# A change to a kernel

A Trainium2 kernel in raw Bass. Each change is traced through the code before it is run; then its result is given, and at the end why.

## The inputs

From the reference program:

~~~python
kernel_name = 'mk_flamingo_gated_d2_seqx_r8_b63ef2'
~~~

The reference program's inputs, by name, type and shape:

~~~text
x: float32 [8, 256, 256]
ctx_2048: float32 [8, 64, 256]
g_xattn: float32 [2]
g_ffn: float32 [2]
L0_xattn_Wq: float32 [256, 256]
L0_xattn_Wg: float32 [256, 256]
L0_xattn_bg: float32 [256]
L0_xattn_Wkv: float32 [512, 256]
L0_xattn_Wo: float32 [256, 256]
L0_ffn_router_w: float32 [8, 256]
L0_ffn_w_gate: float32 [8, 256, 176]
L0_ffn_w_up: float32 [8, 256, 176]
L0_ffn_w_down: float32 [8, 176, 256]
L0_ffn_sw_gate: float32 [256, 704]
L0_ffn_sw_up: float32 [256, 704]
L0_ffn_sw_down: float32 [704, 256]
L0_ffn_shared_gate_w: float32 [256]
L1_xattn_Wq: float32 [256, 256]
L1_xattn_bq: float32 [256]
L1_xattn_Wkv: float32 [256, 512]
L1_xattn_bkv: float32 [512]
L1_xattn_Wp: float32 [256, 256]
L1_xattn_bp: float32 [256]
L1_ffn_router_w: float32 [16, 256]
L1_ffn_gate_w: float32 [16, 176, 256]
L1_ffn_up_w: float32 [16, 176, 256]
L1_ffn_down_w: float32 [16, 256, 176]
L1_ffn_shared_gate_w: float32 [704, 256]
L1_ffn_shared_up_w: float32 [704, 256]
L1_ffn_shared_down_w: float32 [256, 704]
L1_ffn_se_gate_w: float32 [1, 256]
~~~

## The kernel

This version passes the check below. Parts that the changes do not touch are left out, as marked.

~~~python
from contextlib import ExitStack
import concourse.bass as bass
from concourse import mybir
F32 = mybir.dt.float32
F16 = mybir.dt.float16
I32 = mybir.dt.int32
U32 = mybir.dt.uint32
ACT = mybir.ActivationFunctionType
ALU = mybir.AluOpType
AX = mybir.AxisListType.X
P = 128
D = 256
# ... lines 13 to 23 left out
def gated_flamingo(nc, a, out):
# ... lines 25 to 40 left out
    TOPK = (2, 4)
    NG = tuple(((T * TOPK[l] + E[l] * (P - 1)) // P + 1) // 2 for l in range(2))
# ... lines 43 to 47 left out
    with ExitStack() as ctx:
# ... lines 49 to 158 left out
        def at_least(eng, s, base, n):
            if isinstance(base, int) and base + n <= 0:
                return
            assert isinstance(base, int) or n > 0, "a wait on a register's value has to be positive"
            if isinstance(s, Count):
                s, n = s.sem, n + s.start
            if isinstance(base, int):
                if base + n > 0:
                    eng.wait_ge(s, base + n)
            else:
                eng.wait_ge(s, base + n)
# ... lines 170 to 194 left out
        def stats(*tiles):
            nc.vector.drain()
            for n, t in enumerate(tiles):
                nc.vector.bn_stats(bst[:, n, :], x_sb[:, t, :])
            nc.vector.drain()
            for n, t in enumerate(tiles):
# ... lines 201 to 206 left out
        def mm3(out_, lhs, rhs, more=False, begun=False):
            for c in range(C):
                for n, (i, j) in enumerate(HL):
# ... lines 210 to 240 left out
        r_rows = both("r_rows", TOPK[0])
# ... lines 242 to 267 left out
        CR = (4, 4)
        e_ld = list(zip(*(both(f"e_ld{u}", 32 * len(range(u, NG[0], XR))) for u in range(XR))))
        e_st = list(zip(*(both(f"e_st{u}", 16 * len(range(u, NG[0], 2))) for u in range(2))))
        c_ld = list(zip(*(both(f"c_ld{r}", 16 * TOPK[0] * len(range(r, NT, CR[0]))) for r in range(max(CR)))))
# ... lines 272 to 275 left out
        onehot_c = [w0_as_f32.bitcast(F16)[:, 0:TOPK[l] * NT * NS[l]].rearrange("p (k j t) -> p k j t", k=TOPK[l], t=NT)
# ... lines 277 to 283 left out
        rows_at = ([xnf_flat[:, r * 2 * D:(r + 1) * 2 * D] for r in range(CR[0])],
# ... lines 285 to 294 left out
        LIST_STEP = tuple(CHOICES + k + 4 for k in TOPK)
# ... lines 296 to 325 left out
        def list_pe(pe, l, k):
# ... lines 327 to 330 left out
            if k == TOPK[l] - 1:
# ... lines 332 to 373 left out
        def best_dve(dve, l):
            n, k_ = E[l], TOPK[l]
# ... lines 376 to 393 left out
        def best_slots(dve, l):
            n, k_ = E[l], TOPK[l]
# ... lines 396 to 451 left out
        def slots_dve(dve, l):
            k_ = TOPK[l]
# ... lines 454 to 478 left out
        def list_dve(dve, l):
            k_, n = TOPK[l], NS[l]
# ... lines 481 to 497 left out
            nc.vector.tensor_scalar(past_i[:, :, :], past_f[:, :, :], 0.0, 16.0, ALU.max, ALU.mult).then_inc(past_ready, 1)
        def route_part_dve(dve, l, s):
            k_ = TOPK[l]
            if s < CHOICES:
                best_dve(dve, l)
            elif s == CHOICES:
                weights_dve(dve, l)
            elif s == CHOICES + 1:
                bases_dve(dve, l)
            elif s == CHOICES + 2:
                slots_dve(dve, l)
            elif CHOICES + 3 <= s < CHOICES + 3 + k_:
                rows_dve(dve, l, s - CHOICES - 3)
            elif s == LIST_STEP[l] - 1:
                tiles_dve(dve, l)
            elif s == LIST_STEP[l]:
                list_dve(dve, l)
        def route_part_pe(pe, l, s):
            k_ = TOPK[l]
            if s == CHOICES + 1:
                counts_pe(pe, l)
            elif s == CHOICES + 3:
                tiles_pe(pe, l)
            elif CHOICES + 4 <= s < CHOICES + 4 + k_:
                list_pe(pe, l, s - CHOICES - 4)
        def table_dma(sp, l):
            for j in range(NT // 2):
                at_least(sp, r_xn[l], 0, j + 1)
                at_least(sp, r_xd[l], 0, j + 1)
                sp.dma_start(token_rows(xw[l], 2 * j, 2, slice(0, D)), xnf[:, 2 * j:2 * j + 2, :]).then_inc(stored[l].sem, 16)
            at_least(sp, r_wd[l], 0, 1)
            for i in range(2):
                t = i * NT // 2
                sp.dma_start(token_rows(xw[l], t, NT // 2, slice(D, PK[l])), ex[:, t:t + NT // 2, 0:E[l]])\
                    .then_inc(wstored[l].sem, 16)
        def zero_fill(sp, l):
            sp.dma_start(xw[l][T // 2:T // 2 + P, :], zero[:, 0:PK[l]]).then_inc(zeroed[l], 16)
        ZERO_PARTS = 16
        def zero_slots(sp, n):
            tiles = NS[1] // ZERO_PARTS
            sp.dma_start(ys[1][n * tiles * P:(n + 1) * tiles * P, :].rearrange("(n p) d -> n p d", p=P),
                         xw[1][T // 2:T // 2 + P, 0:D].unsqueeze(0).broadcast_to([tiles, P, D])).then_inc(table_zeroed, 16)
        def rows_dma(sp, l):
            for g in range(NG[l]):
                at_least(sp, e_y[l], 0, g + 1)
                sp.dma_start(ys[l][2 * g * P:(2 * g + 2) * P, :].rearrange("(n p) d -> p n d", p=P),
                             yb[g % 2].rearrange("p (n d) -> p n d", n=2)).then_inc(e_st[l][g % 2].sem, 16)
                if l == 0 and g % 3 == 1 and g // 3 < LOOP_ITEMS:
                    load_item(sp, FIRST_ITEMS + 4 + g // 3)
        def out_dma(sp):
            for t in range(NT):
                at_least(sp, c_used[1], 0, t + 1)
                at_least(sp, s_accr[1], 0, t // 4 + 1)
                sp.dma_start(out.rearrange("(t p) d -> t p d", p=P)[t], x_sb[:, t, :]).then_inc(out_done, 16)
        def ffn_pool(pl, l):
            def gather(g):
                at_least(pl, e_h[l], 0, g + 1 - XR)
                for n in range(2):
                    nc.gpsimd.indirect_dma_start(xg[l][:, 2 * (g % XR) + n, :], None, xw[l][:, :],
                                                 bass.IndirectOffsetOnAxis(ap=ids[:, 2 * g + n:2 * g + n + 1], axis=0))\
                        .then_inc(e_ld[l][g % XR].sem, 16)
            if l == 0:
                split_items(pl, 0, FIRST_ITEMS)
            at_least(pl, r_ids[l], 0, 1)
            at_least(pl, stored[l], 0, 16 * (NT // 2))
            at_least(pl, wstored[l], 0, 32)
            pl.wait_ge(zeroed[l], 16)
            for g in range(NG[l]):
                gather(g)
                n = g - 2
                if l == 0 and n >= 0 and n // 3 < LOOP_ITEMS:
                    split_part(pl, FIRST_ITEMS + n // 3, n % 3)
        def needed_rows(pl, end):
            at_least(pl, r_place[1], 0, 1)
            pl.wait_ge(past_ready, 1)
            past = [nc.gpsimd.value_load(past_i[0:1, u, end:end + 1], min_val=0, max_val=8 * NG[1] - 16) for u in range(2)]
            for u in range(2):
                at_least(pl, e_st[1][u], past[u], 16)
                nc.gpsimd.tensor_tensor(past_seen[:, u, end:end + 1], mhalf[0:1, 0:1], mhalf[0:1, 0:1], ALU.add)
        def stored_rows(pl, l):
# ... lines 578 to 587 stand in the diff
        def shared_sums(l, s):
            return 6 if l == 1 and s // KSH % 2 else 4
        def sums_ahead(l):
            return 2 if l == 1 else 1
        def ffn_pe(pe, l):
            def shared_gate_up(s):
                u, k, b = s % 2, s % KSH, s // KSH
                at_least(pe, s_h[l], 0, s - 1)
                for h in range(2 if k < SFULL else 1):
                    last = mm3(PS[:, 2 * u + h, :], lambda i, c: sgu[:, i, c, (2 * k + h) * P:(2 * k + h + 1) * P],
                               lambda j, c: xnT[:, j, c, b * 512:(b + 1) * 512])
                last.then_inc(s_gu[l].sem, 1)
            def shared_down(s):
                k, v = s % KSH, s % HR
                r = P if k < SFULL else SREM
                at_least(pe, s_hl[l], 0, s + 1)
                if k == 0:
                    at_least(pe, s_accr[l], 0, s // KSH + 1 - sums_ahead(l))
                first = shared_sums(l, s)
                for i in range(4):
                    for n, (h, j) in enumerate(HL):
                        last = nc.tensor.matmul(PS[:, first + i // 2, i % 2 * D:(i % 2 + 1) * D],
                                                wkh[0:r, HR * h + v, i * P:(i + 1) * P],
                                                sdn[0:r, j, k, :], start=(k == 0 and n == 0 and i % 2 == 0),
                                                stop=(k == KSH - 1 and n == 2), skip_group_check=True)
                last.then_inc(s_d[l].sem, 1)
            at_least(pe, r_lgc[l], 0, NT // 2)
            pe.wait_ge(shared_ready[l], 1)
            for s in range(FIRST_STEPS[l]):
                route_part_pe(pe, l, s)
                if s < HALF:
                    shared_gate_up(s)
                if 2 <= s < HALF + 2:
                    shared_down(s - 2)
            pe.wait_ge(experts_ready[l], 1)
            at_least(pe, r_tiles[l], 0, 1)
            at_least(pe, s_h[l], 0, HALF)
            at_least(pe, s_accr[l], 0, HALF // KSH)
            at_least(pe, r_ids[l], 0, 1)
            def transposes(base, s):
                at_least(pe, e_ld[l][s % XR], base * 8, 32 * (s // XR + 1))
                for n in range(2):
                    for c in range(C):
                        last = nc.tensor.transpose(PS[:, 4 + s % 2, (2 * n + c) * P:(2 * n + c + 1) * P],
                                                   xg[l][:, 2 * (s % XR) + n, c * P:(c + 1) * P], idf[:, :])
                last.then_inc(e_xT[l].sem, 1)
            def experts(base, s):
                j = slice(2 * (base + s), 2 * (base + s) + 2) if isinstance(base, int) else bass.ds(base * 2 + 2 * s, 2)
                return nc.values_load_multi_w_load_instructions(
                    texp[0:1, j], [mybir.EngineType.PE], min_val=0, max_val=E[l] - 1,
                    skip_runtime_bounds_check_because="the table's entries are clamped to E - 1 where it is written")[1]
            def group(base, s):
                u = s % 2
                if inside(base, s, 0, NG[l] - 1):
                    transposes(base, s + 1)
                if inside(base, s, 0, NG[l]):
                    e = experts(base, s)
                    at_least(pe, e_xl[l], base, s + 1)
                    for n in range(2):
                        last = mm3(PS[:, 2 * u + n, 0:EG], lambda i, c: wkh[:, 2 * u + i, (2 * n + c) * P:(2 * n + c + 1) * P],
                                   lambda h, c: GU[l][:, bass.ds(e[n], 1), h, c, :].rearrange("p o n -> p (o n)"))
                    last.then_inc(e_gu[l].sem, 1)
                at_least(pe, e_hl[l], base, s - 1)
                if inside(base, s, 1, NG[l] + 1):
                    at_least(pe, e_h[l], base, s)
                    for n in range(2):
                        for c in range(C):
                            last = nc.tensor.transpose(PS[0:EC, 6, (2 * n + c) * P:(2 * n + c + 1) * P],
                                                       wk1[:, 3 - u, n * EI + c * EC:n * EI + (c + 1) * EC], idf[:, :])
                    last.then_inc(e_hT[l].sem, 1)
                if inside(base, s, 2, NG[l] + 2):
                    e = experts(base, s - 2)
                    at_least(pe, e_y[l], base, s - 2)
                    for n in range(2):
                        last = mm3(PS[:, 7, n * D:(n + 1) * D],
                                   lambda i, c: wkh[0:EC, 4 + 2 * u + i, (2 * n + c) * P:(2 * n + c + 1) * P],
                                   lambda h, c: DN[l][:, bass.ds(e[n], 1), h, c, :].rearrange("p o n -> p (o n)"))
                    last.then_inc(e_d[l].sem, 1)
            transposes(0, 0)
            steps(pe, NG[l] + 2, XR, XR, 3, group)
# ... lines 668 to 723 left out
        def ffn_dve(dve, l):
# ... lines 725 to 734 left out
            def combine(t):
                r = t % CR[l]
                at_least(dve, c_ld[l][r], 0, 16 * TOPK[l] * (t // CR[l] + 1))
# ... lines 738 to 914 left out
        def keys_pe_products(pe, j):
            if j > 0:
                pe.wait_ge(p_kf, j)
            for t in (2 * j, 2 * j + 1):
                bank = PS[:, 7, t % 2 * D:(t % 2 + 1) * D]
                for c in range(C):
                    for n, (i, h) in enumerate(HL):
# ... lines 922 to 1038 left out
        def rows_step(s):
            G = 1 if s == 2 else s // GSTEPS + 2 if s % GSTEPS == GSTEPS - 1 else None
            return G if G is not None and G < GROUPS else None
# ... lines 1042 to 1046 left out
        def attn1_pe(pe):
# ... lines 1048 to 1095 left out
            for s in range(STEPS):
# ... lines 1097 to 1108 left out
                if G is not None:
                    queries_pe(pe, G)
                for j in range(2):
                    G = query_step(s, 4 + j)
                    if G is not None:
                        query_products(pe, G, j)
                    G = query_step(s, 10 + 2 * j)
                    if G is not None:
                        query_transposes(pe, 2 * G + j)
                o = output_step(s, 13, 4)
                if o is not None:
                    output_transposes(o)
                for j in range(2):
                    o = output_step(s, 15 + j, 6)
                    if o is not None:
                        project(o, j)
            meet(pe, 3)
        def attn1_act(act):
# ... lines 1127 to 1145 left out
            for s in range(STEPS):
# ... lines 1147 to 1157 left out
                if G is not None:
                    queries_act(act, G)
                for j in range(2):
                    G = query_step(s, 11 + 2 * j)
                    if G is not None:
                        query_copies(act, 2 * G + j)
                o = output_step(s, 14, 4)
                if o is not None:
                    output_high(o)
            meet(act, 3)
        def attn1_dve(dve, combine):
# ... lines 1169 to 1195 left out
            for s in range(STEPS):
                t, pair = s // PAIRS, s % PAIRS
                G = query_step(s, 5)
                if G is not None:
                    queries_low(dve, G)
                o = output_step(s, 16, 5)
                if o is not None:
                    output_low(o)
                o = output_step(s, 18, 7)
                if o is not None:
# ... lines 1206 to 1221 left out
                if G is not None:
                    query_fractions(dve, G)
                o = output_step(s, 18, 8)
                if o is not None:
# ... lines 1226 to 1275 left out
        def split_turn(s):
            free = [r for r in range(NQ) if rows_step(r) is None and all(query_step(r, j) is None for j in (7, 8, 9, 10))]
# ... lines 1278 to 1307 left out
        def _(sp):
# ... lines 1309 to 1315 left out
            for n, name in enumerate(("bq", "bk", "bp")):
# ... lines 1317 to 1363 left out
        def split_on_pool(pl, slot, seen, cols, hi, lo, rows=P):
# ... lines 1365 to 1447 left out
        def ahead_pool(pl, inverse_deviation):
            stored_rows(pl, 0)
            for t in range(0, 4):
                gather_rows(pl, 0, t)
            split_items(pl, LATER_ITEMS, LATER_ITEMS + 1)
            for t in range(4, 7):
                gather_rows(pl, 0, t)
            inverse_deviation(2, 0, EARLY)
            for t in range(7, 9):
                gather_rows(pl, 0, t)
            pl.wait_ge(nm_ready, 2)
            queries(pl, 0)
            for t in range(9, 14):
                gather_rows(pl, 0, t)
# ... lines 1462 to 1464 left out
            for t in range(14, NT):
                gather_rows(pl, 0, t)
            split_items(pl, LATER_ITEMS + 1, BEFORE_KEYS)
        def attn1_pool(pl, inverse_deviation):
# ... lines 1469 to 1471 left out
                    nc.gpsimd.tensor_scalar(h_e[s % NE][:, h], h_e[s % NE][:, h], 255.0, MAGIC + RB_BITS,
                                            ALU.mult, ALU.add).then_inc(h_int, 1)
            for s in range(NQ):
                integers(s)
                if s == 3:
                    inverse_deviation(3, EARLY, NT)
                n, part = split_turn(s)
                if part == 0:
                    split_scaled(pl, n)
                if part == 1:
                    split_low(pl, n)
                G = rows_step(s)
                if G is not None:
                    if 2 * G == EARLY:
                        pl.wait_ge(nm_ready, 3)
                    queries(pl, G)
                for j in range(2):
                    G = query_step(s, 7 + 2 * j)
                    if G is not None:
                        query_integers(pl, 2 * G + j)
                    G = query_step(s, 8 + 2 * j)
                    if G is not None:
                        query_parts(pl, 2 * G + j)
        @block.gpsimd
        def _(pl):
            nc.gpsimd.memset(zero[:, :], 0.0).then_inc(const_ready, 1)
            nc.gpsimd.memset(mhalf[:, :], -0.5)
            nc.gpsimd.memset(idf[:, :], 0.0)
            nc.gpsimd.memset(ones_h[:, :], 1.0)
            nc.gpsimd.memset(headmask[:, :], 1.0)
            nc.gpsimd.memset(lower[:, :, :], 1.0)
            nc.gpsimd.memset(selm[:, :, :], 0.0)
            whole = xnf[:, NT - 1, :].bitcast(I32)
            nc.gpsimd.iota(whole[:, 0:IO], pattern=[[1, IO]], base=0, channel_multiplier=0)
            for i in range(2):
                nc.gpsimd.iota(whole[:, IO + i * NT // 2:IO + (i + 1) * NT // 2], pattern=[[P, NT // 2]], base=i * (T // 2 + P) - T // 2,
                               channel_multiplier=1)
            nc.gpsimd.iota(whole[:, IO + NT:IO + NT + 1], pattern=[[0, 1]], base=T // 2, channel_multiplier=1)
            pl.drain()
            nc.gpsimd.affine_select(out=idf[:, :], in_=idf[:, :], compare_op=ALU.not_equal, fill=1.0, base=0,
                                    pattern=[[-1, P]], channel_multiplier=1)
            nc.gpsimd.affine_select(out=tri[:, :], in_=ones_h[:, :], compare_op=ALU.is_gt, fill=0.0, base=0,
                                    pattern=[[1, P]], channel_multiplier=-1)
            hm = headmask[:, :].rearrange("p (b d) -> p b d", d=HD)
            nc.gpsimd.affine_select(out=hm, in_=hm, compare_op=ALU.is_ge, fill=0.0, base=0,
                                    pattern=[[-HD, P // HD], [0, HD]], channel_multiplier=1)
            nc.gpsimd.affine_select(out=lower[:, :, :], in_=lower[:, :, :], compare_op=ALU.is_gt, fill=0.0, base=0,
                                    pattern=[[1, 16], [-1, 16]], channel_multiplier=0)
            nc.gpsimd.tensor_copy(io[:, :], whole[:, 0:IO])
            nc.gpsimd.tensor_copy(rid[:, :], whole[:, IO:IO + NT])
            nc.gpsimd.tensor_copy(pio[:, :], whole[:, IO + NT:IO + NT + 1])
            for e in range(16):
                nc.gpsimd.memset(order[:, e:e + 1], float(16 - e))
            pl.drain()
            nc.gpsimd.affine_select(out=hm, in_=hm, compare_op=ALU.is_ge, fill=0.0, base=HD - 1,
                                    pattern=[[HD, P // HD], [0, HD]], channel_multiplier=-1)
            nc.gpsimd.tensor_copy(idh[:, :], idf[:, :])
            pl.drain().then_inc(const_ready, 1)
            pl.wait_ge(ld_small, 112)
            nc.gpsimd.tensor_scalar(bg[:, :], bg[:, :], SW, 0.0, ALU.mult, ALU.add)
            nc.gpsimd.tensor_scalar(brow32, brow32, SW, 0.0, ALU.mult, ALU.add)
            pl.drain()
            nc.gpsimd.tensor_copy(bgh[:, 0, :], bg[:, :])
            nc.gpsimd.tensor_copy(brow[:, :, 0, :], brow32)
            pl.drain()
            nc.gpsimd.tensor_tensor(bgh[:, 1, :], bg[:, :], bgh[:, 0, :], ALU.subtract)
            nc.gpsimd.tensor_tensor(brow[:, :, 1, :], brow32, brow[:, :, 0, :], ALU.subtract)
            pl.drain().then_inc(rows_ready, 1)
            def inverse_deviation(n, first=0, end=NT):
                pl.wait_ge(stats_ready, n + 1)
                nc.gpsimd.tensor_tensor(rstd[:, first:end], ve[:, first:end], mhalf[:, first:end],
                                        ALU.pow).then_inc(rstd_ready, 1)
            inverse_deviation(0)
            split_layer0(pl)
            inverse_deviation(1)
            split_experts0(pl, E[0] - 2, E[0])
            ffn_pool(pl, 0)
            ahead_pool(pl, inverse_deviation)
            attn1_pool(pl, inverse_deviation)
            inverse_deviation(4)
# ... lines 1552 to 1563 stand in the diff
            nc.scalar.activation(ctxT[:, 0].rearrange("p c n -> p (c n)"), ctxf, ACT.Copy).then_inc(hi_done, 1)
            act.wait_ge(ld_w0, 16)
            for cols in W0_PARTS:
                nc.scalar.activation(wa0[:, 0, :, cols], w0v[:, :, cols], ACT.Copy, scale=SW).then_inc(hi_done, 1)
            def high_w1():
                act.wait_ge(ld_w1, 16)
                nc.scalar.activation(wqp[:, 0, :, 0:D], w1v[:, :, 0:D], ACT.Copy, scale=SW)
                nc.scalar.activation(wkv[:, 0, :, :], w1v[:, :, D:3 * D], ACT.Copy, scale=SW).then_inc(hi_done, 1)
                act.wait_ge(ld_rw, 32)
                for l in range(2):
                    nc.scalar.activation(rw[l][:, 0].rearrange("p c n -> p (c n)"), rwf[l], ACT.Copy, scale=SW).then_inc(hi_done, 1)
                act.wait_ge(ld_small, 112)
                nc.scalar.activation(tg[:, :], g4[:, :], ACT.Tanh).then_inc(tg_ready, 1)
            for t in range(KT + 1):
                u = t % 2
                if t < KT:
                    act.wait_ge(kv_ps, t + 1)
                    if t >= 2:
                        act.wait_ge(sum_ps, t - 1)
                    nc.scalar.activation(wk1[:, 2 * u, 0:D], PS[:, u, 0:D], ACT.Exp, scale=1 / SW)
                    nc.scalar.activation(wk1[:, 2 * u, D:2 * D], PS[:, u, 0:D], ACT.Relu, scale=1 / SW)
                    nc.scalar.activation(wkh[:, 2 * u, 0:D], PS[:, u, D:2 * D], ACT.Copy, scale=1 / SW).then_inc(kv_parts, 1)
                    act.wait_ge(kv_k, t + 1)
                    nc.scalar.activation(wkh[:, 2 * u + 1, 0:D], wk1[:, 2 * u + 1, 0:D], ACT.Copy).then_inc(kv_kh, 1)
                if t == 0:
                    high_w1()
                for b in (2 * t - 2, 2 * t - 1) if t >= 1 else ():
                    act.wait_ge(sum_f, b + 1)
                    nc.scalar.activation(KV[:, 0, b].rearrange("p m k e -> p (m k e)"), la_t[b % 2],
                                         ACT.Copy).then_inc(sum_hi, 1)
            meet(act, 1)
            act.wait_ge(nm_ready, 1)
            def normalise(base, s):
                at_least(act, a_xT, base, s - 1)
                for i in range(2):
                    if isinstance(base, int):
                        t = 2 * (base + s) + i
                        xt, r, m = x_sb[:, t, :], rstd[:, t:t + 1], nmr[:, t:t + 1]
                    else:
                        t = bass.ds(base * 2 + (2 * s + i), 1)
                        xt, r, m = x_sb[:, t, :].rearrange("p o d -> p (o d)"), rstd[:, t], nmr[:, t]
                    last = nc.scalar.activation(xnf[:, 2 * (s % 2) + i, :], xt, ACT.Identity, bias=m, scale=r)
                last.then_inc(a_xn, 1)
            def high_x(base, s):
                at_least(act, a_xT, base, s + 1)
                nc.scalar.activation(la_x[s % 2][0], PS[:, 0, :], ACT.Copy).then_inc(a_xh, 1)
            def batch(s):
                if s < NB - 1:
                    high_x(0, s + 1)
                if s < NB - 2:
                    normalise(0, s + 2)
                if 3 <= s < NB + 3:
                    at_least(act, a_ogT, 0, s - 2)
                    at_least(act, a_out, 0, s - 3)
                    nc.scalar.activation(la_oh, PS[:, 5, :], ACT.Copy).then_inc(a_ogh, 1)
                if s < NB:
                    at_least(act, a_qg, 0, s + 1)
                    at_least(act, a_phi, 0, s)
                    nc.scalar.activation(la_e, PS[:, 1, :], ACT.Exp, scale=1 / SW)
                    nc.scalar.activation(la_r, PS[:, 1, :], ACT.Relu, scale=1 / SW)
                    at_least(act, a_og, 0, s - 1)
                    nc.scalar.activation(la_t[s % 2], PS[:, 2, :], ACT.Tanh, scale=0.5 / SW).then_inc(a_act, 1)
                    at_least(act, a_phi, 0, s + 1)
                    at_least(act, a_nd, 0, s)
                    nc.scalar.activation(la_ph, la_phi, ACT.Copy).then_inc(a_phih, 1)
                if s == 1:
                    values_act_weights(act)
                if s == 3:
                    values_act_copies(act)
                if s in (4, 5):
                    keys_act_rows(act, s - 4)
                if 7 <= s < 7 + KT:
                    keys_act(act, s - 7)
            normalise(0, 0)
            normalise(0, 1)
            high_x(0, 0)
            for s in range(NB + 3):
                batch(s)
            meet(act, 2)
            route_act(act, 0)
# ... lines 1644 to 1648 left out
        def _(dve):
# ... lines 1650 to 1652 left out
            for n, cols in enumerate(W0_PARTS):
# ... lines 1654 to 1766 left out
        def _(pe):
# ... lines 1768 to 1774 left out
            for t in range(KT):
# ... lines 1776 to 1785 left out
                for b in (2 * t, 2 * t + 1):
                    r = slice(SB_ * (b % 2), SB_ * (b % 2 + 1))
                    for m in range(C):
# ... lines 1789 to 1791 left out
                        for n, (i, j) in enumerate(HL):
# ... lines 1793 to 1812 left out
            def batch(s):
# ... lines 1814 to 1827 left out
                if 1 <= s < NB + 1:
                    at_least(pe, a_phil, 0, s)
                    at_least(pe, a_og, 0, s - 1)
                    for k in range(2):
                        for i in range(2):
                            for m in range(C):
                                n_ = P // HD if k else P
                                o_ = PS[:, 3 + k, (i * C + m) * n_:(i * C + m + 1) * n_]
                                for n, (h, j) in enumerate(HL):
# ... lines 1837 to 1872 left out
def laid_out(inputs):
# ... lines 1874 to 1886 left out
    for l, (g, u, d) in enumerate(((v["L0_ffn_sw_gate"], v["L0_ffn_sw_up"], v["L0_ffn_sw_down"]),
# ... lines 1888 to 1910 left out
~~~

## The check

Each version is built for the chip and then run in the instruction-level simulator with its race detector on. The run must end, and the outputs must be finite and agree with the reference within bounds. A version can fail by a data race, a semaphore race, a deadlock, NaN or inf, wrong values, a read of memory that it has not written, or a refusal by the build. The simulator fills memory that was never written with NaN and refuses most reads of bytes that still belong to an earlier tile.

## Change 1, to the kernel above

~~~diff
--- before.py
+++ after.py
@@ -578,10 +578,12 @@
             at_least(pl, r_place[l], 0, 1)
             for u in range(2):
                 at_least(pl, e_st[l][u], 0, 16 * len(range(u, NG[l], 2)))
-        def gather_rows(pl, l, t, slots=None):
+        def gather_rows(pl, l, t, slots=None, behind=None):
             r = t % CR[l]
             at_least(pl, c_used[l], 0, t + 1 - CR[l])
-            for k in slots or range(TOPK[l]):
+            for n, k in enumerate(slots or range(TOPK[l])):
+                if behind is not None:
+                    at_least(pl, c_ld[l][behind % CR[l]], 0, 16 * (TOPK[l] * (behind // CR[l]) + n + 1))
                 nc.gpsimd.indirect_dma_start(yr[l][r][:, k, :], None, ys[l][:, :],
                                              bass.IndirectOffsetOnAxis(ap=place[:, k, t:t + 1], axis=0))\
                     .then_inc(c_ld[l][r].sem, 16)
@@ -1552,12 +1554,12 @@
             ffn_pool(pl, 1)
             needed_rows(pl, 0)
             for t in range(CR[1]):
-                gather_rows(pl, 1, t, (3, 2, 1))
+                gather_rows(pl, 1, t, (3, 2, 1), t - 1 if t > 0 else None)
             needed_rows(pl, 1)
             for t in range(CR[1]):
                 gather_rows(pl, 1, t, (0,))
             for t in range(CR[1], NT):
-                gather_rows(pl, 1, t)
+                gather_rows(pl, 1, t, None, t - 1)
         @block.scalar
         def _(act):
             act.wait_ge(ld_ctx, 16)
~~~

### Trace

1. Hunk one gives `gather_rows` a parameter `behind` and, before each indirect DMA, a Pool wait on `c_ld[l][behind % CR[l]]` at `16 * (TOPK[l] * (behind // CR[l]) + n + 1)`. Hunk two passes `t - 1` in the first layer-1 loop (slots `(3, 2, 1)`, t from 1 to 3) and in the last loop (t from 4 to NT-1). Semaphores touched: `c_ld[1][0..3]`. No buffer, shape or index of a DMA moves.

2. Constants. `TOPK = (2, 4)`, `CR = (4, 4)`. `c_ld` is built by `both(f"c_ld{r}", 16 * TOPK[0] * len(range(r, NT, CR[0])))`, and `at_least` adds `s.start` for a `Count`, so layer 1 probably continues on layer 0's semaphore from that start; the body of `both` is left out. The existing consumer wait is `at_least(dve, c_ld[l][r], 0, 16 * TOPK[l] * (t // CR[l] + 1))`, in the same base convention as the new wait.

3. First loop. t=0: `behind` is None; three DMAs on ring 0, total 48. t=1: waits on ring 0 at 16*(0+1)=16, then 32, then 48, each followed by one DMA on ring 1. t=2: ring 1 at 16, 32, 48. t=3: ring 2 at the same. Each level can be reached: 48 increments are already issued on the ring waited for. No hang arises here.

4. Is a wait at 16 with three DMAs in flight on ring 0 a semaphore race? The three gathers of t=0 are issued without any wait between them, all `.then_inc(c_ld[l][r].sem, 16)`. The Trainium skill's DMA page states that each DMA's sixteen engines post +1 separately, that engines finish independently, and that with two DMAs in flight on one semaphore an intermediate level may be filled by the later DMA's completions. So the value 16 on ring 0 can be met by increments of k=3, k=2 or k=1 in any mixture. The wait at 16 therefore names no particular DMA. The level 32 has the same defect; 48 is the full total and is unambiguous.

5. Does the issue order repair that? All are indirect DMAs from the Pool queue. The same page says two DMAs through the same engine are not ordered in completion and that only the completion semaphore orders them. At t=0 nothing separates the three. The condition "a wait that different increments can meet" is thus met at t=1, n=0, on every schedule in which the gathers are in flight together; as a happens-before relation it is met regardless of timing.

6. Does passing code already wait at partial levels? `at_least(pl, e_st[1][u], past[u], 16)` waits on store counts part way, but those stores alternate between two semaphores, and each `rows_dma` store waits on `e_y`; these DMAs come from one SP queue. `table_dma` increments `stored[l].sem` several times, and the consumer waits for the full `16 * (NT // 2)`. `e_ld` has two gathers per group, and `transposes` waits at `32 * (s // XR + 1)`, a whole group; the next group on that slot waits on `e_h`. `c_ld` itself is consumed at `16 * TOPK` multiples, with `c_used` guarding reuse of the ring. Of these, the `e_st` wait is the one taken midway, with possibly a later store of the same parity in flight: `e_y` at g+1 does not show that store g-2 finished unless the producer of `yb` waits on it, which buffer reuse demands, though that line is left out. The printed pattern otherwise keeps whole groups.

7. Last loop. t=4: `behind`=3, ring 3 at 16*(4*0+1)=16 up to 64. Ring 3 received 48 in the first loop and 16 from the `(0,)` loop, total 64, so it is reachable. t=5: `behind`=4, ring 0 at 16*(4+1)=80, 96, 112, 128; the four gathers of t=4 were issued with waits on ring 3 between them, which do not order the ring-0 increments with each other. At 80 any of those four can answer. For t=NT-1, `behind`=NT-2 is reachable in the same way, so no deadlock arises.

8. Data effect. The new waits only delay Pool; `c_used` and `c_ld` consumers are unchanged, so yr, ys and place are accessed in the former order and values would stay right.

9. Weighing: no hang, no data fault, legal operands. The partial-level waits over several unordered DMAs on one semaphore are the fault, first met at t=1, level 16. The forecast is a semaphore race report; the remaining doubt is whether the detector treats successive increments from one Pool queue as ordered.

Verdict before the run: it fails with a semaphore race (chance of passing: 27 in 100).

### Result

The version failed with a semaphore race.

~~~text
SemaphoreRace: Pool (I-2143) waits for semaphore $208 c_ld0 >= 144, which can be met by Pool (I-2134) (incremented it to 144) and also by Pool (I-2140) (incremented it to 176): on hardware the wait may pass after either.
~~~

## Trying a fix

Step 4 found it: level 16 above start 128 is the message's 144 on `c_ld0`; I-2134 (144) and I-2140 (176) are unordered t=0 gathers. Waiting for the earlier row's whole count, once per row, cures both loops and still holds each row behind its predecessor.

~~~diff
--- before.py
+++ after.py
@@ -582,7 +582,8 @@
             r = t % CR[l]
             at_least(pl, c_used[l], 0, t + 1 - CR[l])
-            for n, k in enumerate(slots or range(TOPK[l])):
-                if behind is not None:
-                    at_least(pl, c_ld[l][behind % CR[l]], 0, 16 * (TOPK[l] * (behind // CR[l]) + n + 1))
+            slots = slots or range(TOPK[l])
+            if behind is not None:
+                at_least(pl, c_ld[l][behind % CR[l]], 0, 16 * (TOPK[l] * (behind // CR[l]) + len(slots)))
+            for k in slots:
                 nc.gpsimd.indirect_dma_start(yr[l][r][:, k, :], None, ys[l][:, :],
                                              bass.IndirectOffsetOnAxis(ap=place[:, k, t:t + 1], axis=0))\
~~~

In the first loop the wait is 48, all that ring has received; in the last it is a multiple of 64, again everything issued. Any further increment on that ring is issued by Pool after the wait, so none can meet it early. Every level is reachable without later Pool work, and the DVE waits are unchanged. A left-out use of `c_ld` is the small remaining risk. Chance of passing: 93 in 100.

The patched version passed the check.

The pass confirms that a full-total wait per row removes the race in both loops; the patched version was not run on a chip. Placed before the row's first gather, it orders more than the cure needs: the change let a row's first gathers overlap the previous row's later ones, and that overlap is given up. The same full-total wait before a later gather of the row would keep some of it.

## Why change 1 failed

A wait for at least a count of DMA increments in flight is safe against an uncounted increment only if that increment is ordered after the wait, or after the increments that it counted. Settled tool behaviour gives this rule; for the wait at 144, the second and third gathers of t=0 meet neither condition.

On a chip an early pass would only issue a gather sooner. Before the change Pool had no such wait: `c_used` and the DVE's full-total wait in `combine` guarded the data.

The trace in hindsight. Steps 4 and 5 decided it. Step 2 rested on the left-out body of `both`; the message supports its "probably continues". Step 6 leaned on the left-out writer of `yb` for `e_st`; the first kernel and the patched version both pass with that wait, but no result here isolates its ground. The result settles the doubt in step 9: the detector does not take successive gather increments from the Pool queue as ordered. The ambiguous levels that step 7 named in the last loop, such as 80, are absent from the patched version, which waits there only at multiples of 64 above the start.

To carry over. When a wait is added on a semaphore that several DMAs increment, check that every increment its level does not count is ordered after the wait or after the increments that it counts, even if the wait only paces issue. A wait between the DMAs gives the second order only if it shows that the counted ones are complete; the waits on ring 3 between the gathers of t=4 do not.
